# A change to a kernel

A Trainium2 kernel in raw Bass. Each change is traced through the code before it is run; then its result is given, and at the end why.

## The inputs

The reference program's inputs, by name, type and shape:

~~~text
x: float32 [8, 256, 128, 128]
L0_conv_offset_w: float32 [8, 256, 3, 3]
L0_conv_offset_b: float32 [8]
L0_conv_mod_w: float32 [4, 256, 3, 3]
L0_conv_mod_b: float32 [4]
L0_conv_kv_w: float32 [512, 256, 1, 1]
L0_conv_kv_b: float32 [512]
L0_conv_out_w: float32 [256, 256, 1, 1]
L0_conv_out_b: float32 [256]
L1_conv_weight: float32 [256, 1]
L1_conv_bias: float32 [256, 1]
~~~

## The kernel

This version passes the check below. Parts that the changes do not touch are left out, as marked.

~~~python
from contextlib import ExitStack
import concourse.bass as bass
from concourse import mybir
ALU = mybir.AluOpType
ACT = mybir.ActivationFunctionType
AX_X = mybir.AxisListType.X
F32 = mybir.dt.float32
U32 = mybir.dt.uint32
P = 128
C, H, W = 256, 128, 128
PIX = H * W
CC = C // P
G = 4
CG = C // G
NTAP = 9
NO = 3 * G
NT = NTAP * NO
NA = C + NT
ROWS = 4
BP = ROWS * W
BLOCKS = H // ROWS
PAIRS = BLOCKS // 2
NJ = ROWS * G
PATCH = 4 * CG
ENT = 2 * CG
VROWS = H
VROW = G * W * ENT
IMG = VROWS * VROW
QR = 2 * ROWS
NQ = H // QR
NH = NJ // 2
RING = 4
SHORT = 2
SAMP_FREE = 4
S0 = 4 * BP
YB = 2 * BP
NY = PIX // YB
GN1 = 8
GZ = 16
EPS_GN, EPS_Z = 1e-5, 1e-4
MAGIC = 12582912.0
def newton_factors():
    low, factors = (EPS_Z / (4 * GZ)) ** 0.5, []
    while low < 1 - 1e-9:
        f = min(2.6, 3 / (1 + low + low * low)) ** 0.5
        factors.append(f)
        low = min(f * r * (3 - (f * r) ** 2) / 2 for r in (low, 1.0))
    return factors
FACTORS = newton_factors()
def deform_zca_kernel(nc, B, x, wA, biasA, bias_off, wO, bias_o, w_z, bias_z, out):
    v2 = [nc.dram_tensor(f"v2_{j}", [IMG], F32, kind="Internal").ap() for j in range(2)]
    x1 = nc.dram_tensor("x1", [B, CC, P, PIX], F32, kind="Internal").ap()
    x_v = x.rearrange("b (c p) h w -> b p c (h w)", p=P)
    out_v = out.rearrange("b (c p) h w -> b p c (h w)", p=P)
    x1_v = x1.rearrange("b c p n -> b p c n")
    v2_flat = [v.rearrange("(a n) -> a n", a=1) for v in v2]
    v2_rows = [v.rearrange("(r x e) -> x r e", x=W, e=ENT) for v in v2]
    ctx = ExitStack()
    with ctx:
        def sb(name, shape, dt=F32):
            return ctx.enter_context(nc.sbuf_tensor(name, shape, dt))
        def ps(name):
            return ctx.enter_context(nc.psum_tensor(name, [P, 512], F32))
        def sem(name):
            return ctx.enter_context(nc.semaphore(name))
        ident = sb("ident", [P, P])
        shift = sb("shift", [P, 3, P])
        avg8 = sb("avg8", [P, P])
        same16 = sb("same16", [P, P])
        wA_sb = sb("wA_sb", [P, CC, NA])
        wO_sb = sb("wO_sb", [P, CC, C])
        biasA_sb = sb("biasA_sb", [P, NA])
        off_b = sb("off_b", [P, NO])
        bo_sb = sb("bo_sb", [P, CC])
        wz_sb = sb("wz_sb", [P, CC])
        bz_sb = sb("bz_sb", [P, CC])
        grid = sb("grid", [P, H, 2 * G])
        first_patch = sb("first_patch", [P, QR, G])
        opening = sb("opening", [P, 4, CC])
        wB = sb("wB", [P, CC, NA])
        mean_bc = sb("mean_bc", [P, CC, P])
        biasB = sb("biasB", [P, NA])
        taps = sb("taps", [P, 2, QR + 2, NT])
        index = sb("index", [P, H * G], U32)
        weight = sb("weight", [P, H * G * 4])
        xa_mem = [sb(f"xa_mem{m}", [P, CC, 2, BP]) for m in range(2)]
        vring = [sb(f"vring{m}", [P, QR + 1, G, 2, CG]) for m in range(2)]
        index_now = [sb(f"index_now{n}", [P, NJ], U32) for n in range(RING)]
        patch = [sb(f"patch{n}", [P, NJ, PATCH]) for n in range(RING)]
        samp_mem = sb("samp_mem", [P, 2, ROWS, C])
        sampT = sb("sampT", [P, CC, BP])
        xr_mem = [sb(f"xr_mem{m}", [P, CC, 2, BP]) for m in range(2)]
        x1T = sb("x1T", [P, ROWS, CC, P + 1])
        gram = sb("gram", [P, B, CC, P + 1])
        xs_mem = sb("xs_mem", [P, CC, 2, BP])
        bst = sb("bst", [P, CC, BLOCKS, 6])
        mv = sb("mv", [P, CC, 2])
        msq = sb("msq", [P, CC])
        mean_x = sb("mean_x", [P, CC])
        rstd_x = sb("rstd_x", [P, CC])
        pt = {n: sb("p_" + n, [P, QR, 2 * G]) for n in ("ix", "a", "b", "c", "m0", "m1")}
        pm = {n: sb("p_" + n, [P, QR, G]) for n in ("tm", "th", "w0", "w1", "ia")}
        xa = [[mem[:, :, j, :] for j in range(2)] for mem in xa_mem]
        xs = [xs_mem[:, :, j, :] for j in range(2)]
        xr = [[mem[:, :, j, :] for j in range(2)] for mem in xr_mem]
        samp = [samp_mem[:, j, :, :] for j in range(2)]
        small = sb("small", [P, 256 + CC * P + CC])
        psA = [ps(f"psA{i}") for i in range(2)]
        psI = ps("psI")
        psT = [ps(f"psT{i}") for i in range(2)]
        psO = [ps(f"psO{i}") for i in range(2)]
        psG = ps("psG")
        NU = 2 + NQ
        const_ld = sem("const_ld")
        consts = sem("consts")
        zeros = sem("zeros")
        passed = sem("passed")
        setup_v = sem("setup_v")
        st_ld = sem("st_ld")
        st_used = sem("st_used")
        st0_ld = [sem(f"st0_ld{j}") for j in range(2)]
        st0_used = [sem(f"st0_used{j}") for j in range(2)]
        st_v = sem("st_v")
        st_a = sem("st_a")
        xa_ld = [sem(f"xa_ld{m}") for m in range(2)]
        row_full = [[sem(f"row_full{j}{r}") for r in range(ROWS)] for j in range(2)]
        psA_free = [sem(f"psA_free{j}") for j in range(2)]
        v_row = sem("v_row")
        v_dup = sem("v_dup")
        v_st = [sem(f"v_st{m}") for m in range(2)]
        w_ready = sem("w_ready")
        psI_full = sem("psI_full")
        psI_free = sem("psI_free")
        place_v = sem("place_v")
        mod_in = sem("mod_in")
        mod_out = sem("mod_out")
        placed = sem("placed")
        index_cp = sem("index_cp")
        got = [[sem(f"got{n}{h}") for h in range(2)] for n in range(RING)]
        halved = sem("halved")
        edge = sem("edge")
        weighted = sem("weighted")
        sampled = [[sem(f"sampled{j}{h}") for h in range(2)] for j in range(2)]
        psT_full = [sem(f"psT_full{j}") for j in range(2)]
        psT_free = [sem(f"psT_free{j}") for j in range(2)]
        psO_full = [sem(f"psO_full{j}") for j in range(2)]
        psO_free = [sem(f"psO_free{j}") for j in range(2)]
        xr_ld = [sem(f"xr_ld{m}") for m in range(2)]
        x1_st = [sem(f"x1_st{m}") for m in range(2)]
        psG_full = [sem(f"psG_full{j}") for j in range(2)]
        psG_free = sem("psG_free")
        wh_v = sem("wh_v")
        wh_p = sem("wh_p")
        wh_a = sem("wh_a")
        ns_t = sem("ns_t")
        ns_zy = sem("ns_zy")
        ns_zt = sem("ns_zt")
        ns_new = sem("ns_new")
        map_v = sem("map_v")
        y_ld = [sem(f"y_ld{j}") for j in range(NY)]
        y_mm = [sem(f"y_mm{j}") for j in range(NY)]
        y_add = [sem(f"y_add{j}") for j in range(NY)]
        y_st = [sem(f"y_st{j}") for j in range(NY)]
        taps_all = taps[:, :, :, :].rearrange("p m r n -> p (m r n)")
        x1T_all = x1T[:, :, :, :].rearrange("p r c n -> p (r c n)")
        sampT_all = sampT[:, :, :].rearrange("p c n -> p (c n)")
        wB_all = wB[:, :, :].rearrange("p c n -> p (c n)")
        def area(base, at, n):
            return base[:, at:at + n]
        def alone(eng):
            eng.sem_inc(passed, 1)
        def run(eng, image, first_conv):
            image(None, None, 0)
            first_conv()
            image(None, 0, 1)
            if B > 2:
                with eng.Fori(0, B - 2) as b:
                    image(b, b + 1, b + 2)
            image(B - 2, B - 1, None)
            image(B - 1, None, None)
        def pairs(eng, pair):
            pair(0, 0, 0)
            with eng.Fori(0, PAIRS // 2 - 1) as h:
                pair(eng.snap(h * 2 + 1), 1, h)
                pair(eng.snap(h * 2 + 2), 0, eng.snap(h + 1))
            pair(PAIRS - 1, 1, PAIRS // 2 - 1)
        def ends(i):
            return isinstance(i, int) and i == 0, isinstance(i, int) and i == PAIRS - 1
        def conv_of(a, s, i, m, q):
            return (s, 0, 0, 0) if ends(i)[1] else (a, i + 1, 1 - m, q + m)
        def offsets_use(b, q, more):
            if ends(q)[1]:
                return (b + 1) * NU + (3 if more else 1)
            return b * NU + 4 + q
        xs0 = [patch[j][:, :, :].rearrange("p j e -> p (j e)").rearrange("p (c n) -> p c n", c=CC)
               for j in range(2)]
        conv_bank = {False: (*psA, *psA), True: (*psA, *psO)}
        block = ctx.enter_context(nc.Block())
        gm = area(small, 0, CC * B).rearrange("p (c b) -> p c b", b=B)
        rs = area(small, 16, CC * B).rearrange("p (c b) -> p c b", b=B)
        sums = area(small, 32, CC * B).rearrange("p (c b) -> p c b", b=B)
        st2 = area(small, 48, CC * B * 2).rearrange("p (c b k) -> p c b k", b=B, k=2)
        g_b = area(small, 80, CC * B).rearrange("p (c b) -> p c b", b=B)
        a_b = area(small, 96, CC * B).rearrange("p (c b) -> p c b", b=B)
        d_b = area(small, 112, CC * B).rearrange("p (c b) -> p c b", b=B)
        mu = area(small, 128, CC)
        gmu = area(small, 136, CC * B).rearrange("p (c b) -> p c b", b=B)
        cst = area(small, 152, CC * B).rearrange("p (c b) -> p c b", b=B)
        tr = area(small, 168, CC)
        rtr = area(small, 172, CC)
        srt = area(small, 176, CC)
        var = area(small, 184, CC * B).rearrange("p (c b) -> p c b", b=B)
        scr = area(taps_all, 0, CC * B * P).rearrange("p (c b n) -> p c b n", b=B, n=P)
        cov = area(x1T_all, 0, CC * P).rearrange("p (c n) -> p c n", n=P)
        Y = area(x1T_all, 256, CC * P).rearrange("p (c n) -> p c n", n=P)
        Z = area(x1T_all, 512, CC * P).rearrange("p (c n) -> p c n", n=P)
        T = area(x1T_all, 768, CC * P).rearrange("p (c n) -> p c n", n=P)
        rowsT = area(sampT_all, 0, CC * 4 * P).rearrange("p (c k n) -> p c k n", k=4, n=P)
        dg = area(wB_all, 0, CC * P).rearrange("p (c n) -> p c n", n=P)
        pw = area(wB_all, 256, CC * P).rearrange("p (c n) -> p c n", n=P)
        amap = area(small, 256, CC * P).rearrange("p (c n) -> p c n", n=P)
        i15 = area(wB_all, 512, P)
        cnow = area(small, 512, CC)
        y_buf = [mem[:, :, :, :].rearrange("p c j n -> p c (j n)") for mem in (*xa_mem, xs_mem)]
        y_buf += [v[:, half * ROWS:(half + 1) * ROWS, :, :, :].rearrange("p r g k e -> p (r g k e)")
# ... lines 226 to 231 left out
        P_STATS = 1
        P_ROWS = P_STATS + 1
        P_GRAM = P_ROWS + CC
        P_CROSS = P_GRAM + CC * B
        P_TRACE = P_CROSS + CC
        P_PW = P_TRACE + 1
        P_CST = P_PW + CC
        @block.sync
        def _(eng):
# ... lines 241 to 248 left out
            def pixels(b, i):
                return x_v[bass.ds(b, 1), :, :, bass.ds(eng.snap(i * (2 * BP)), 2 * BP)]\
                    .rearrange("a p c n -> (a p) c n")
            def load_s(b, i):
                src = pixels(b, i)
                eng.wait_ge(st_used, (b - 1) * PAIRS + i + 1)
                alone(eng)
                eng.dma_start(xs_mem[:, :, :, :].rearrange("p c j n -> p c (j n)"), src)\
                   .then_inc(st_ld, 16)
            def load_a(b, i, m):
                src = pixels(b, i)
                if not (isinstance(b, int) and isinstance(i, int) and b == 0 and i == 0):
                    eng.wait_ge(row_full[1][ROWS - 1], b * PAIRS + i)
                    alone(eng)
                eng.dma_start(xa_mem[m][:, :, :, :].rearrange("p c j n -> p c (j n)"), src)\
                   .then_inc(xa_ld[m], 16)
            def load_r(b, i, m, q):
                src = pixels(b, i)
                eng.wait_ge(x1_st[m], (b * (PAIRS // 2) + q) * 16 + 16)
                alone(eng)
                eng.dma_start(xr_mem[m][:, :, :, :].rearrange("p c j n -> p c (j n)"), src)\
                   .then_inc(xr_ld[m], 16)
            def image(g, a, s):
                if a is None and g is None:
                    with eng.Fori(0, PIX // S0 // 2) as i:
                        for j in range(2):
# ... lines 275 to 280 left out
                def pair(i, m, q):
                    first, last = ends(i)
                    ca, ci, cm, cq = conv_of(a, s, i, m, q)
                    if ca is not None:
                        load_a(ca, ci, cm)
                    if s is not None and first:
                        load_s(s, 0)
                    if g is not None:
                        load_r(g, i, m, q)
                    if s is not None and not last:
                        load_s(s, i + 1)
                pairs(eng, pair)
            def first_conv():
                load_a(0, 0, 0)
# ... lines 295 to 310 left out
        def _(eng):
            eng.memset(taps[:, 0, 0, :], 0.0).then_inc(setup_v, 1)
            eng.memset(x1T[:, :, :, :], 1.0).then_inc(setup_v, 1)
            eng.memset(gram[:, :, :, :], 0.0).then_inc(setup_v, 1)
            eng.memset(vring[0][:, QR, :, 0, :], 0.0).then_inc(setup_v, 1)
            eng.memset(vring[1][:, QR, :, 0, :], 0.0).then_inc(setup_v, 1)
            eng.wait_ge(consts, 11)
            eng.wait_ge(const_ld, 16 * 7)
# ... lines 319 to 325 left out
            def take_stats(b, i, j):
                eng.wait_ge(st_ld, ((b - 1) * PAIRS + i) * 16 + 16)
                for c in range(CC):
                    ins = eng.bn_stats(bst[:, c, bass.ds(i * 2 + j, 1), :]
                                       .rearrange("p a s -> p (a s)"), xs[j][:, c, :])
                if j == 1:
                    ins.then_inc(st_used, 1)
            NS = 7
            def prep(b):
                count = 0
                def step(ins):
                    nonlocal count
                    count += 1
                    ins.then_inc(st_v, 1)
                    eng.wait_ge(st_v, b * NS + count)
                first = isinstance(b, int) and b == 0
                if first:
                    for j in range(2):
                        eng.wait_ge(st0_used[j], PIX // S0 // 2 + 1)
                else:
                    eng.wait_ge(st_used, b * PAIRS + 1)
                if not isinstance(b, int):
                    alone(eng)
                for c in range(CC):
                    agg = eng.bn_aggr(mv[:, c, :], bst[:, c, :, :].rearrange("p n s -> p (n s)"))
                step(agg)
                step(eng.tensor_tensor(msq[:, :], mv[:, :, 0], mv[:, :, 0], ALU.mult))
                step(eng.tensor_tensor(mv[:, :, 1], mv[:, :, 1], msq[:, :], ALU.add))
                eng.wait_ge(psI_full, b * NU + 1)
                pg = psI[:, 0:CC * 2].rearrange("p (c k) -> p c k", k=2)
                step(eng.tensor_copy(mean_x[:, :], pg[:, :, 0]))
                step(eng.tensor_tensor(msq[:, :], mean_x[:, :], mean_x[:, :], ALU.mult))
                eng.tensor_tensor(rstd_x[:, :], pg[:, :, 1], msq[:, :], ALU.subtract)\
                   .then_inc(psI_free, 1)
                eng.wait_ge(psI_free, b * NU + 2)
                step(eng.tensor_scalar(rstd_x[:, :], rstd_x[:, :], 0.0, EPS_GN, ALU.max, ALU.add))
                eng.wait_ge(st_a, b + 1)
                step(eng.reciprocal(rstd_x[:, :], rstd_x[:, :]))
                assert count == NS
                for c in range(CC):
                    eng.tensor_scalar(wB[:, c, :], wA_sb[:, c, :], rstd_x[:, c:c + 1],
                                      None, ALU.mult).then_inc(w_ready, 1)
                    eng.tensor_copy(mean_bc[:, c, :], mean_x[:, c:c + 1].to_broadcast([P, P]))\
                       .then_inc(w_ready, 1)
                eng.wait_ge(psI_full, b * NU + 2)
                eng.tensor_tensor(biasB[:, :], biasA_sb[:, :], psI[:, 0:NA], ALU.subtract)\
                   .then_inc(psI_free, 1)
                eng.wait_ge(psI_free, b * NU + 3)
            def conv_out(b, i, m, q, j, rows, wide):
                top = ends(i)[0]
                for r in rows:
                    k, row = r % 2, j * ROWS + r
                    eng.wait_ge(row_full[j][r], b * PAIRS + i + 2)
                    if row == 0:
                        eng.wait_ge(v_st[m], (b * (PAIRS // 2) + q) * 16 + 16)
                    if row == QR - 1:
                        eng.wait_ge(v_dup, (b * PAIRS + i) * 5 + 2)
                    dst = vring[m][:, row + 1, :, 0, :]
                    bank = conv_bank[wide][r]
                    eng.tensor_tensor(dst, bank[:, 0:C].rearrange("p (g e) -> p g e", g=G),
                                      biasB[:, 0:C].rearrange("p (g e) -> p g e", g=G), ALU.add)\
                       .then_inc(v_row, 1)
                    if row == 0 and top:
                        eng.memset(taps[:, 1 - m, QR + 1, :], 0.0)
                        eng.memset(taps[:, m, 0, :], 0.0)
                    elif row == 0:
                        eng.tensor_tensor(taps[:, 1 - m, QR + 1, :], bank[:, C:NA], biasB[:, C:NA],
                                          ALU.add)
                    elif row == QR - 1:
                        eng.tensor_tensor(taps[:, 1 - m, 0, :], bank[:, C:NA], biasB[:, C:NA],
                                          ALU.add)
                    eng.tensor_tensor(taps[:, m, row + 1, :], bank[:, C:NA], biasB[:, C:NA], ALU.add)\
                       .then_inc(psA_free[k], 1)
            NV = 18
            def place(b, q, more):
                ix, a, bb, cc, m0, m1 = (pt[n][:, :, :] for n in ("ix", "a", "b", "c", "m0", "m1"))
                tm, th, w0, w1, ia = (pm[n][:, :, :] for n in ("tm", "th", "w0", "w1", "ia"))
                pq = psI[:, 0:QR * NO].rearrange("p (r o) -> p r o", o=NO)
                base = (b * NQ + q) * NV
                use = offsets_use(b, q, more)
                count = 0
                def step(ins):
                    nonlocal count
                    count += 1
                    ins.then_inc(place_v, 1)
                    return base + count
                eng.wait_ge(psI_full, use)
                eng.tensor_tensor(tm, pq[:, :, 2 * G:NO],
                                  off_b[:, 2 * G:NO].unsqueeze(1).to_broadcast([P, QR, G]),
                                  ALU.add).then_inc(mod_in, 1)
                eng.tensor_tensor(a, pq[:, :, 0:2 * G], grid[:, bass.ds(q * QR, QR), :],
                                  ALU.add).then_inc(psI_free, 1)
                eng.wait_ge(psI_free, use + 1)
                position = step(eng.tensor_scalar(ix, a, W / (W - 1.0), 0.5, ALU.mult,
                                                  ALU.subtract))
                eng.wait_ge(place_v, position)
                low = step(eng.tensor_scalar(a, ix, 0.5, 0.0, ALU.subtract, ALU.max))
                eng.wait_ge(place_v, low)
                high = step(eng.tensor_scalar(a, a, W - 2.0, MAGIC, ALU.min, ALU.add))
                eng.wait_ge(place_v, high)
                corner = step(eng.tensor_scalar(a, a, MAGIC, None, ALU.subtract))
                eng.wait_ge(place_v, corner)
                distance = step(eng.tensor_tensor(ix, ix, a, ALU.subtract))
                column = step(eng.scalar_tensor_tensor(ia, a[:, :, 0:G], float(ENT),
                                                       first_patch[:, :, :], ALU.mult, ALU.add))
                eng.wait_ge(place_v, distance)
                right = step(eng.tensor_scalar(bb, ix, -1.0, 1.0, ALU.mult, ALU.add))
                right1 = step(eng.tensor_scalar(cc, ix, -1.0, 2.0, ALU.mult, ALU.add))
                eng.wait_ge(place_v, column)
                step(eng.scalar_tensor_tensor(
                    index[:, bass.ds(q * (QR * G), QR * G)].rearrange("p (r g) -> p r g", g=G),
                    a[:, :, G:2 * G], float(VROW), ia, ALU.mult, ALU.add))
                eng.wait_ge(place_v, right)
                step(eng.scalar_tensor_tensor(m0, ix, 1.0, bb, ALU.add, ALU.min))
                eng.wait_ge(place_v, right1)
                hats = step(eng.tensor_tensor(m1, ix, cc, ALU.min))
                eng.wait_ge(mod_out, b * NQ + q + 1)
                factor = step(eng.tensor_scalar(th, th, 1.0, None, ALU.add))
                eng.wait_ge(place_v, hats)
                eng.wait_ge(place_v, factor)
                step(eng.scalar_tensor_tensor(w0, m0[:, :, G:2 * G], 0.0, th, ALU.max, ALU.mult))
                rows = step(eng.scalar_tensor_tensor(w1, m1[:, :, G:2 * G], 0.0, th, ALU.max,
                                                     ALU.mult))
                eng.wait_ge(place_v, rows)
                wv = weight[:, bass.ds(q * (QR * G * 4), QR * G * 4)]\
                    .rearrange("p (r g k) -> p r g k", g=G, k=4)
                for k, (mx, wy) in enumerate(((m0, w0), (m0, w1), (m1, w0), (m1, w1))):
                    stored = step(eng.scalar_tensor_tensor(wv[:, :, :, k], mx[:, :, 0:G], 0.0, wy,
                                                           ALU.max, ALU.mult))
                eng.wait_ge(place_v, stored)
                assert count == NV
                eng.sem_inc(placed, 1)
# ... lines 458 to 481 left out
            def residual(b, i, m, q, j):
                eng.wait_ge(xr_ld[m], (b * (PAIRS // 2) + q) * 16 + 16)
                for o in range(CC):
                    eng.wait_ge(psO_full[o], (b * PAIRS + i) * 2 + j + 2)
                    eng.scalar_tensor_tensor(xr[m][j][:, o, :], psO[o][:, :], bo_sb[:, o:o + 1],
                                             xr[m][j][:, o, :], ALU.add, ALU.add)\
                       .then_inc(psO_free[o], 1)
            def gram_add(b, i):
                eng.wait_ge(psG_full[1], b * PAIRS + i + 2)
                eng.wait_ge(psG_free, b * PAIRS + i + 1)
                gb = gram[:, bass.ds(b, 1), :, :].rearrange("p a c n -> p (a c n)")
                eng.tensor_tensor(gb, gb, psG[:, 0:CC * (P + 1)], ALU.add).then_inc(psG_free, 1)
            def image(g, a, s):
                if a is None and g is None:
                    with eng.Fori(0, PIX // S0 // 2) as i:
                        for j in range(2):
                            eng.wait_ge(st0_ld[j], i * 16 + 16)
                            for c in range(CC):
                                for n in range(S0 // BP):
                                    at = (i * 2 + j) * (S0 // BP) + n
                                    ins = eng.bn_stats(bst[:, c, bass.ds(at, 1), :]
                                                       .rearrange("p a s -> p (a s)"),
                                                       xs0[j][:, c, n * BP:(n + 1) * BP])
                            ins.then_inc(st0_used[j], 1)
                    return
                def pair(i, m, q):
                    first, last = ends(i)
                    ca, ci, cm, cq = conv_of(a, s, i, m, q)
                    prepare = last and ca is not None
                    if last and a is not None and s is None:
                        eng.memset(taps[:, m, QR + 1, :], 0.0).then_inc(edge, 1)
                    for j in range(2):
                        if ca is not None and not (prepare and j == 0):
                            conv_out(ca, ci, cm, cq, j, (0, 1), g is None)
                        if g is not None:
                            sample(g, i, m, q, j, 0)
                            sample(g, i, m, q, j, 1)
                        if s is not None and first:
                            take_stats(s, j, 0)
                            take_stats(s, j, 1)
                        elif s is not None and not last:
                            take_stats(s, i + 1, j)
                        if ca is not None and not (prepare and j == 0):
                            conv_out(ca, ci, cm, cq, j, (2, 3), g is None)
                        if a is not None and j == 1:
                            place(a, i, s is not None)
                        if g is not None:
                            if j == 1:
                                residual(g, i, m, q, 0)
                                if not first:
                                    gram_add(g, i - 1)
                            elif not first:
                                residual(g, i - 1, 1 - m, q - 1 + m, 1)
                        if prepare and j == 0:
                            prep(ca)
                            conv_out(ca, ci, cm, cq, j, range(ROWS), g is None)
                pairs(eng, pair)
                if g is not None:
                    residual(g, PAIRS - 1, 1, PAIRS // 2 - 1, 1)
                    gram_add(g, PAIRS - 1)
            def first_conv():
                prep(0)
                eng.sem_inc(psI_free, 1)
                for j in range(2):
                    conv_out(0, 0, 0, 0, j, range(ROWS), True)
            run(eng, image, first_conv)
            done = 0
            def step(ins):
                nonlocal done
                done += 1
                ins.then_inc(wh_v, 1)
                eng.wait_ge(wh_v, done)
            eng.wait_ge(psG_free, B * PAIRS + 1)
            step(eng.tensor_copy(sums, gram[:, :, :, P:P + 1].rearrange("p b c n -> p c (b n)")))
            step(eng.tensor_scalar(st2[:, :, :, 0], sums, 1.0 / PIX, None, ALU.mult))
            for c in range(CC):
                step(eng.tensor_tensor(scr[:, c, :, :], gram[:, :, c, 0:P],
                                       ident[:, :].unsqueeze(1).to_broadcast([P, B, P]), ALU.mult))
            step(eng.tensor_reduce(var, scr, AX_X, ALU.add))
            step(eng.tensor_scalar(st2[:, :, :, 1], var, 1.0 / PIX, None, ALU.mult))
            mark["w_channels"] = done
            eng.wait_ge(wh_p, P_STATS)
            pg = psI[:, 0:CC * B * 2].rearrange("p (c b k) -> p c b k", b=B, k=2)
            step(eng.tensor_copy(gm, pg[:, :, :, 0]))
            step(eng.tensor_tensor(var, gm, gm, ALU.mult))
            step(eng.tensor_tensor(var, pg[:, :, :, 1], var, ALU.subtract))
            step(eng.tensor_scalar(var, var, 0.0, EPS_GN, ALU.max, ALU.add))
            mark["w_variance"] = done
            eng.wait_ge(wh_a, 1)
            step(eng.reciprocal(rs, var))
            step(eng.tensor_tensor(g_b, gm, rs, ALU.mult))
            step(eng.tensor_tensor(a_b, sums, rs, ALU.mult))
            step(eng.scalar_tensor_tensor(d_b, g_b, float(PIX), a_b, ALU.mult, ALU.subtract))
# ... lines 575 to 590 left out
            for c in range(CC):
                for b in range(B):
                    n = c * B + b
                    eng.wait_ge(wh_p, P_GRAM + n)
                    if b == 0:
                        step(eng.tensor_scalar(cov[:, c, :], psA[n % 2][:, 0:P], rs[:, c, b:b + 1],
                                               None, ALU.mult))
                    else:
                        step(eng.scalar_tensor_tensor(cov[:, c, :], psA[n % 2][:, 0:P],
                                                      rs[:, c, b:b + 1], cov[:, c, :],
# ... lines 601 to 663 left out
        def _(eng):
            for free in (st_used, *st0_used, *row_full[0], *row_full[1], *psO_free,
                         *psO_full, *psG_full, psG_free, *psA_free, psI_free, v_dup, *y_add):
                eng.sem_inc(free, 1)
            for free in (*sampled[0], *sampled[1]):
# ... lines 669 to 671 left out
            eng.memset(ident[:, :], 0.0).then_inc(zeros, 1)
            eng.memset(shift[:, :, :], 0.0).then_inc(zeros, 1)
            eng.memset(avg8[:, :], 1.0 / GN1).then_inc(zeros, 1)
            eng.memset(same16[:, :], 1.0).then_inc(zeros, 1)
# ... lines 676 to 678 left out
            for d in range(3):
                eng.affine_select(out=shift[:, d, :], in_=shift[:, d, :], compare_op=ALU.not_equal,
                                  fill=1.0, base=1 - d, pattern=[[-1, P]],
                                  channel_multiplier=1).then_inc(consts, 1)
# ... lines 683 to 695 left out
            eng.iota(grid[:, :, G:2 * G], pattern=[[1, H], [0, G]], base=0, channel_multiplier=0,
                     allow_small_or_imprecise_dtypes=True).then_inc(consts, 1)
            eng.iota(first_patch[:, :, :], pattern=[[0, QR], [1, G]], base=G, channel_multiplier=0,
                     allow_small_or_imprecise_dtypes=True).then_inc(consts, 1)
            def gather(b, k, i, m, j):
                n = 2 * m + j
                eng.wait_ge(sampled[j][1], b * PAIRS + i + 1)
                eng.wait_ge(index_cp, (b * PAIRS + i) * 2 + j + 1)
                alone(eng)
                for t in range(NJ):
                    eng.indirect_dma_start(
                        out=patch[n][:, t, :], out_offset=None, in_=v2_flat[k],
                        in_offset=bass.IndirectOffsetOnAxis(ap=index_now[n][:, t:t + 1], axis=1),
                    ).then_inc(got[n][t // NH], 16)
# ... lines 710 to 757 left out
                       .then_inc(ns_zt, 1)
            eng.wait_ge(wh_v, mark["w_root_of_cov"])
            for c in range(CC):
                eng.matmul(psA[c][:, 0:P], Z[:, c, :], dg[:, c, :], start=True, stop=True)\
                   .then_inc(wh_p, 1)
            eng.wait_ge(wh_v, mark["w_pw"])
            for c in range(CC):
                eng.matmul(psG[:, c * B:(c + 1) * B], pw[:, c, :], gmu[:, c, :],
                           start=True, stop=True).then_inc(wh_p, 1)
        @block.tensor
        def _(eng):
            eng.wait_ge(consts, 11)
            eng.wait_ge(const_ld, 16 * 7)
            def prep(b):
                eng.wait_ge(st_v, b * 7 + 3)
                eng.wait_ge(psI_free, b * NU + 1)
                eng.matmul(psI[:, 0:CC * 2], avg8[:, :], mv[:, :, :].rearrange("p c k -> p (c k)"),
                           start=True, stop=True).then_inc(psI_full, 1)
                eng.wait_ge(w_ready, (b + 1) * 4)
                eng.wait_ge(psI_free, b * NU + 2)
                for c in range(CC):
                    mm = eng.matmul(psI[:, 0:NA], mean_bc[:, c, :], wB[:, c, :],
                                    start=(c == 0), stop=(c == CC - 1))
                mm.then_inc(psI_full, 1)
            def conv_rows(b, i, m, q, j, rows, wide):
                if j == 0 and 0 in rows:
                    eng.wait_ge(xa_ld[m], (b * (PAIRS // 2) + q) * 16 + 16)
                for r in rows:
                    k = r % 2
                    free = (b * PAIRS + i) * 4 + 2 * j + r // 2 + (0 if wide else 1)
                    if not (isinstance(free, int) and free == 0):
                        eng.wait_ge(psA_free[k], free)
                    for c in range(CC):
                        mm = eng.matmul(conv_bank[wide][r][:, 0:NA], xa[m][j][:, c, r * W:(r + 1) * W],
                                        wB[:, c, :], start=(c == 0), stop=(c == CC - 1))
                    mm.then_inc(row_full[j][r], 1)
            def offsets(b, q, m, more):
                bottom = ends(q)[1] and not more
                for k in range(2):
                    eng.wait_ge(psA_free[k], (b * PAIRS + q) * 4 + (5 if bottom else 7))
                if bottom:
                    eng.wait_ge(edge, 1)
                eng.wait_ge(psI_free, offsets_use(b, q, more))
                for t in range(NTAP):
                    dy, dx = t // 3, t % 3
                    mm = eng.matmul(psI[:, 0:QR * NO].rearrange("p (r o) -> p r o", o=NO),
                                    shift[:, dx, :],
                                    taps[:, m, dy:dy + QR, t * NO:(t + 1) * NO],
                                    start=(t == 0), stop=(t == NTAP - 1))
                mm.then_inc(psI_full, 1)
            def turn_samples(b, i, j):
                for h in range(2):
                    eng.wait_ge(sampled[j][h], b * PAIRS + i + 3)
                for c in range(CC):
                    eng.wait_ge(psT_free[c], (b * PAIRS + i) * 4 + 2 * j + SAMP_FREE)
                    for r in range(ROWS):
                        mm = eng.transpose(psT[c][:, r * W:(r + 1) * W],
                                           samp[j][:, r, c * P:(c + 1) * P], ident[:, :])
                    mm.then_inc(psT_full[c], 1)
            def out_conv(b, i, j):
                for h in range(CC):
                    eng.wait_ge(psT_free[h], (b * PAIRS + i) * 4 + 2 * j + SAMP_FREE + 1)
                for o in range(CC):
                    eng.wait_ge(psO_free[o], (b * PAIRS + i) * 2 + j + 1)
                    for h in range(CC):
                        mm = eng.matmul(psO[o][:, :], wO_sb[:, h, o * P:(o + 1) * P],
                                        sampT[:, h, :], start=(h == 0), stop=(h == CC - 1))
                    mm.then_inc(psO_full[o], 1)
            def turn_x1(b, i, m, j):
                for o in range(CC):
                    eng.wait_ge(psO_free[o], (b * PAIRS + i) * 2 + j + 2)
                for h in range(2):
                    eng.wait_ge(psT_free[h], (b * PAIRS + i) * 4 + 2 * j + SAMP_FREE + 1)
                    for r in range(2):
                        for c in range(CC):
                            at = (r * CC + c) * P
                            row = 2 * h + r
                            mm = eng.transpose(psT[h][:, at:at + P],
                                               xr[m][j][:, c, row * W:(row + 1) * W], ident[:, :])
                    mm.then_inc(psT_full[h], 1)
            def gram_block(b, i, j):
                opens, closes = j == 0, j == 1
                for h in range(2):
                    eng.wait_ge(psT_free[h], (b * PAIRS + i) * 4 + 2 * j + SAMP_FREE + 2)
                if opens:
                    eng.wait_ge(psG_free, b * PAIRS + i + 1)
                for c in range(CC):
                    for r in range(ROWS):
                        mm = eng.matmul(psG[:, c * (P + 1):(c + 1) * (P + 1)], x1T[:, r, c, 0:P],
                                        x1T[:, r, c, :], start=(opens and c == 0 and r == 0),
                                        stop=(closes and c == CC - 1 and r == ROWS - 1))
                mm.then_inc(psG_full[j], 1)
            def image(g, a, s):
                if a is None and g is None:
                    return
                def pair(i, m, q):
                    first, last = ends(i)
                    ca, ci, cm, cq = conv_of(a, s, i, m, q)
                    prepare = last and ca is not None
                    for j in range(2):
                        def conv(rows):
                            if ca is not None:
                                conv_rows(ca, ci, cm, cq, j, rows, g is None)
                        def before(part):
                            if j == 1:
                                part(g, i, 0)
                            elif not first:
                                part(g, i - 1, 1)
                        def twice_before(part, *ring):
                            if not first:
                                part(g, i - 1, *ring, j)
                        if g is None:
                            if prepare and j == 0:
                                prep(ca)
                            if j == 0:
                                conv(range(ROWS))
                            else:
                                conv((0, 1, 2))
                                offsets(a, i, m, s is not None)
                                conv((3,))
                        else:
                            alongside = not (prepare and j == 0)
                            if alongside:
                                conv((0, 1))
                            twice_before(turn_x1, 1 - m)
                            if alongside:
                                conv((2,))
                            if a is not None and j == 1:
                                offsets(a, i, m, s is not None)
                            if alongside:
                                conv((3,))
                            before(turn_samples)
                            twice_before(gram_block)
                            before(out_conv)
                            if not alongside:
                                prep(ca)
                                conv(range(ROWS))
                pairs(eng, pair)
                if g is not None:
                    turn_x1(g, PAIRS - 1, 1, 0)
                    turn_samples(g, PAIRS - 1, 1)
                    gram_block(g, PAIRS - 1, 0)
                    out_conv(g, PAIRS - 1, 1)
                    turn_x1(g, PAIRS - 1, 1, 1)
                    gram_block(g, PAIRS - 1, 1)
            def first_conv():
                prep(0)
                eng.wait_ge(psI_free, 3)
                eng.sem_inc(psI_full, 1)
                for j in range(2):
                    conv_rows(0, 0, 0, 0, j, range(ROWS), True)
            run(eng, image, first_conv)
            whiten_tensor(eng)
            with eng.Fori(0, B) as b:
                eng.wait_ge(map_v, (b + 1) * (2 * CC))
                alone(eng)
                for j in range(NY):
                    eng.wait_ge(y_ld[j], b * 16 + 16)
                    if j < 2:
                        eng.wait_ge(y_add[j + NY - 2], b + 1)
                    else:
                        eng.wait_ge(y_add[j - 2], b + 2)
                    for k in range(CC * YB // 512):
                        c, at = k // (YB // 512), k % (YB // 512) * 512
                        mm = eng.matmul(y_bank[j % 2][k][:, :], amap[:, c, :],
# ... lines 923 to 925 left out
        def _(eng):
            def root(b):
                eng.wait_ge(st_v, b * 7 + 6)
                eng.activation(rstd_x[:, :], rstd_x[:, :], ACT.Sqrt).then_inc(st_a, 1)
            def dup(b, i, m, j, rows):
                low = j * ROWS + rows[0]
                eng.wait_ge(v_row, (b * PAIRS + i) * QR + low + len(rows))
                if low == 0:
                    eng.activation(vring[m][:, 0, :, 0, :], vring[1 - m][:, QR, :, 0, :], ACT.Copy)\
                       .then_inc(v_dup, 1)
                eng.activation(vring[m][:, low:low + len(rows), :, 1, :],
                               vring[m][:, low + 1:low + len(rows) + 1, :, 0, :], ACT.Copy)\
                   .then_inc(v_dup, 1)
            def v_store(b, k, i, m):
                row = eng.snap(i * (2 * NJ))
                eng.wait_ge(v_dup, (b * PAIRS + i) * 5 + 6)
                eng.dma_start(v2_rows[k][:, bass.ds(row, 2 * NJ), :],
                              vring[m][:, 0:QR, :, :, :].rearrange("p r g k e -> p (r g) (k e)"))\
                   .then_inc(v_st[m], 16)
            def samples_out(b, i, j):
                eng.wait_ge(psO_full[CC - 1], (b * PAIRS + i) * 2 + j + 1)
                for h in range(CC):
                    eng.wait_ge(psT_full[h], (b * PAIRS + i) * 4 + 2 * j + 1)
                    eng.activation(sampT[:, h, :], psT[h][:, :], ACT.Copy).then_inc(psT_free[h], 1)
            def x1_store(b, i, m):
                at = eng.snap(i * (2 * BP))
                bb = eng.snap(b) if not isinstance(b, int) else b
                for o in range(CC):
                    eng.wait_ge(psO_free[o], (b * PAIRS + i) * 2 + 3)
                eng.dma_start(x1_v[bass.ds(bb, 1), :, :, bass.ds(at, 2 * BP)]
                              .rearrange("a p c n -> (a p) c n"),
                              xr_mem[m][:, :, :, :].rearrange("p c j n -> p c (j n)"))\
                   .then_inc(x1_st[m], 16)
            def x1_out(b, i, j):
                eng.wait_ge(psG_full[1 - j], b * PAIRS + i + j + 1)
                for h in range(2):
                    eng.wait_ge(psT_full[h], (b * PAIRS + i) * 4 + 2 * j + 2)
                    eng.activation(x1T[:, 2 * h:2 * h + 2, :, 0:P].rearrange("p r c n -> p (r c) n"),
                                   psT[h][:, :].rearrange("p (q n) -> p q n", n=P), ACT.Copy)\
                       .then_inc(psT_free[h], 1)
            def indices(b, i, m, j):
                n = 2 * m + j
                eng.wait_ge(sampled[j][1], b * PAIRS + i + 1)
                eng.wait_ge(placed, b * NQ + i + 1)
                eng.activation(index_now[n][:, :], index[:, bass.ds((i * 2 + j) * NJ, NJ)], ACT.Copy)\
                   .then_inc(index_cp, 1)
            def modulation(b, q):
                eng.wait_ge(mod_in, b * NQ + q + 1)
                eng.activation(pm["th"][:, :, :], pm["tm"][:, :, :], ACT.Tanh).then_inc(mod_out, 1)
            def image(g, a, s, k):
                def pair(i, m, q):
                    first, last = ends(i)
                    ca, ci, cm, cq = conv_of(a, s, i, m, q)
                    prepare = last and ca is not None
                    for j in range(2):
                        if not last:
                            if g is not None:
                                indices(g, i + 1, 1 - m, j)
                        elif a is not None:
                            indices(a, 0, 0, j)
                        if ca is not None and not (prepare and j == 0):
                            dup(ca, ci, cm, j, (0, 1))
                        if g is not None:
# ... lines 989 to 994 left out
                            elif not first:
                                samples_out(g, i - 1, 1)
                        if prepare and j == 0:
                            root(ca)
                            dup(ca, ci, cm, j, (0, 1))
                        if ca is not None:
                            dup(ca, ci, cm, j, (2, 3))
                            if j == 1:
                                v_store(ca, 1 - k if last else k, ci, cm)
                        if a is not None and j == 1:
                            modulation(a, i)
                pairs(eng, pair)
# ... lines 1007 to 1033 left out
def kernel(x, L0_conv_offset_w, L0_conv_offset_b, L0_conv_mod_w, L0_conv_mod_b, L0_conv_kv_w,
# ... lines 1035 to 1039 left out
    B = x.shape[0]
# ... lines 1041 to 1044 left out
    kv_b = np.asarray(L0_conv_kv_b)[C:][perm]
    taps = np.concatenate([np.asarray(L0_conv_offset_w)[order], np.asarray(L0_conv_mod_w)])
    off_b = np.concatenate([np.asarray(L0_conv_offset_b)[order], np.asarray(L0_conv_mod_b)])
    arrays = {
        "x_dram": arr(x),
        "wA_dram": arr(np.concatenate([kv_w.T, taps.transpose(1, 2, 3, 0).reshape(C, NT)], 1)),
        "biasA_dram": arr(np.concatenate([kv_b, np.zeros(NT, kv_b.dtype)])),
        "bias_off_dram": arr(off_b),
        "wO_dram": arr(np.asarray(L0_conv_out_w)[:, :, 0, 0].T[perm]),
# ... lines 1054 to 1058 left out
    args = [nc.dram_tensor(n, a.shape, mybir.dt.from_np(a.dtype), kind="ExternalInput").ap()
            for n, a in arrays.items()]
    out = nc.dram_tensor("out_dram", x.shape, F32, kind="ExternalOutput").ap()
# ... lines 1062 to 1065 left out
~~~

## The check

Each version is built for the chip and then run in the instruction-level simulator with its race detector on. The run must end, and the outputs must be finite and agree with the reference within bounds. A version can fail by a data race, a semaphore race, a deadlock, NaN or inf, wrong values, a read of memory that it has not written, or a refusal by the build. The simulator fills memory that was never written with NaN and refuses most reads of bytes that still belong to an earlier tile.

## Change 1, to the kernel above

~~~diff
--- before.py
+++ after.py
@@ -81,6 +81,7 @@
         mean_bc = sb("mean_bc", [P, CC, P])
         biasB = sb("biasB", [P, NA])
         taps = sb("taps", [P, 2, QR + 2, NT])
+        tsum = sb("tsum", [P, QR, 3 * NO])
         index = sb("index", [P, H * G], U32)
         weight = sb("weight", [P, H * G * 4])
         xa_mem = [sb(f"xa_mem{m}", [P, CC, 2, BP]) for m in range(2)]
@@ -104,7 +105,6 @@
         xs = [xs_mem[:, :, j, :] for j in range(2)]
         xr = [[mem[:, :, j, :] for j in range(2)] for mem in xr_mem]
         samp = [samp_mem[:, j, :, :] for j in range(2)]
-        small = sb("small", [P, 256 + CC * P + CC])
         psA = [ps(f"psA{i}") for i in range(2)]
         psI = ps("psI")
         psT = [ps(f"psT{i}") for i in range(2)]
@@ -139,6 +139,7 @@
         got = [[sem(f"got{n}{h}") for h in range(2)] for n in range(RING)]
         halved = sem("halved")
         edge = sem("edge")
+        summed = sem("summed")
         weighted = sem("weighted")
         sampled = [[sem(f"sampled{j}{h}") for h in range(2)] for j in range(2)]
         psT_full = [sem(f"psT_full{j}") for j in range(2)]
@@ -161,6 +162,7 @@
         y_mm = [sem(f"y_mm{j}") for j in range(NY)]
         y_add = [sem(f"y_add{j}") for j in range(NY)]
         y_st = [sem(f"y_st{j}") for j in range(NY)]
+        small = samp_mem[:, :, :, :].rearrange("p j r n -> p (j r n)")
         taps_all = taps[:, :, :, :].rearrange("p m r n -> p (m r n)")
         x1T_all = x1T[:, :, :, :].rearrange("p r c n -> p (r c n)")
         sampT_all = sampT[:, :, :].rearrange("p c n -> p (c n)")
@@ -396,6 +398,17 @@
                                           ALU.add)
                     eng.tensor_tensor(taps[:, m, row + 1, :], bank[:, C:NA], biasB[:, C:NA], ALU.add)\
                        .then_inc(psA_free[k], 1)
+            def sum_taps(b, q, m, more):
+                bottom = ends(q)[1] and not more
+                for k in range(2):
+                    eng.wait_ge(psA_free[k], (b * PAIRS + q) * 4 + (5 if bottom else 7))
+                if bottom:
+                    eng.wait_ge(edge, 1)
+                eng.tensor_tensor(tsum[:, :, :], taps[:, m, 0:QR, 0:3 * NO],
+                                  taps[:, m, 1:QR + 1, 3 * NO:6 * NO], ALU.add).then_inc(summed, 1)
+                eng.wait_ge(summed, (b * NQ + q) * 2 + 1)
+                eng.tensor_tensor(tsum[:, :, :], tsum[:, :, :], taps[:, m, 2:QR + 2, 6 * NO:NT],
+                                  ALU.add).then_inc(summed, 1)
             NV = 18
             def place(b, q, more):
                 ix, a, bb, cc, m0, m1 = (pt[n][:, :, :] for n in ("ix", "a", "b", "c", "m0", "m1"))
@@ -525,6 +538,8 @@
                             conv_out(ca, ci, cm, cq, j, (2, 3), g is None)
                         if a is not None and j == 1:
                             place(a, i, s is not None)
+                        if a is not None and j == 0 and not prepare:
+                            sum_taps(a, i, m, s is not None)
                         if g is not None:
                             if j == 1:
                                 residual(g, i, m, q, 0)
@@ -535,6 +550,8 @@
                         if prepare and j == 0:
                             prep(ca)
                             conv_out(ca, ci, cm, cq, j, range(ROWS), g is None)
+                            if a is not None:
+                                sum_taps(a, i, m, s is not None)
                 pairs(eng, pair)
                 if g is not None:
                     residual(g, PAIRS - 1, 1, PAIRS // 2 - 1, 1)
@@ -791,19 +808,13 @@
                         mm = eng.matmul(conv_bank[wide][r][:, 0:NA], xa[m][j][:, c, r * W:(r + 1) * W],
                                         wB[:, c, :], start=(c == 0), stop=(c == CC - 1))
                     mm.then_inc(row_full[j][r], 1)
-            def offsets(b, q, m, more):
-                bottom = ends(q)[1] and not more
-                for k in range(2):
-                    eng.wait_ge(psA_free[k], (b * PAIRS + q) * 4 + (5 if bottom else 7))
-                if bottom:
-                    eng.wait_ge(edge, 1)
+            def offsets(b, q, more):
+                eng.wait_ge(summed, (b * NQ + q) * 2 + 2)
                 eng.wait_ge(psI_free, offsets_use(b, q, more))
-                for t in range(NTAP):
-                    dy, dx = t // 3, t % 3
+                for dx in range(3):
                     mm = eng.matmul(psI[:, 0:QR * NO].rearrange("p (r o) -> p r o", o=NO),
-                                    shift[:, dx, :],
-                                    taps[:, m, dy:dy + QR, t * NO:(t + 1) * NO],
-                                    start=(t == 0), stop=(t == NTAP - 1))
+                                    shift[:, dx, :], tsum[:, :, dx * NO:(dx + 1) * NO],
+                                    start=(dx == 0), stop=(dx == 2))
                 mm.then_inc(psI_full, 1)
             def turn_samples(b, i, j):
                 for h in range(2):
@@ -873,7 +884,7 @@
                                 conv(range(ROWS))
                             else:
                                 conv((0, 1, 2))
-                                offsets(a, i, m, s is not None)
+                                offsets(a, i, s is not None)
                                 conv((3,))
                         else:
                             alongside = not (prepare and j == 0)
@@ -883,7 +894,7 @@
                             if alongside:
                                 conv((2,))
                             if a is not None and j == 1:
-                                offsets(a, i, m, s is not None)
+                                offsets(a, i, s is not None)
                             if alongside:
                                 conv((3,))
                             before(turn_samples)
~~~

### Trace

1. The diff, in order.
- `tsum` is added, [P, 8, 36] F32, 1152 bytes per partition.
- The allocation of `small` (514 F32, 2056 bytes) is removed.
- Semaphore `summed` is added.
- `small` becomes a flat view of `samp_mem` (2 x 4 x 256 = 2048 F32).
- Vector gains `sum_taps`: it waits on `psA_free` and `edge`, reads `taps`, writes `tsum` and increments `summed` twice.
- Vector calls it at j == 0 after `conv_out`, or after `prep` and `conv_out` when `prepare` holds.
- `offsets` on PE loses its `psA_free` and `edge` waits, gains a `summed` wait, and runs 3 matmuls instead of 9.
- Two call sites drop `m`.

2. Space. The `small` areas reach CC*B = 16 elements each, so B is at most 8. With B = 8 the printed allocations before the change come to about 212192 bytes, near the limit of about 208 KiB. The change subtracts 2056 and adds 1152, so the total falls by 904. One more semaphore makes about 140 of the 256 on the core, of which some are reserved. Space cannot be a new fault.

3. Arithmetic. Old tap t = 3*dy + dx reads `taps[:, m, dy:dy + QR, t * NO:(t + 1) * NO]` under `shift[:, dx, :]`. The new first add takes rows 0:8, columns 0:36 (dy = 0) with rows 1:9, columns 36:72 (dy = 1). The second takes rows 2:10, columns 72:108 (dy = 2). Column block dx of `tsum` holds the three taps with that dx. Since the shift depends on dx alone, the sum over matmuls is the same apart from rounding. Shapes: rhs [P, 8, 12], output [P, 8, 12], 96 columns in one bank; `start` at dx 0, `stop` at dx 2. The adds are F32, SBUF to SBUF, all starting at partition 0, and legal on Vector.

4. Can Vector wait for its own future increments? `psA_free[k]` starts at 1 from the Pool block, and each `conv_out` over four rows adds 2 per k. Let N = b*16 + q.
- b = 0, q = 0: `first_conv` does pair 0 (4 increments), then j = 0 of pair 1 adds 2, giving 7. The wait is 0*4 + 7 = 7.
- Middle, q = 7: pairs 0..7 give 32, plus 2, plus 1 = 35. The wait is 28 + 7 = 35.
- q = 15 with more: 16 pairs give 64, `conv_out` of the next image's pair 0 at j = 0 adds 2, plus 1 = 67. The wait is 60 + 7 = 67, and this call stands after that `conv_out`.
- q = 15 without more: 64 + 1 = 65, the wait is 60 + 5 = 65 relative to the image's base. `edge` comes from the memset at the head of the same pair.
Each wait equals exactly the increments already issued, so none waits on itself, and no other set of increments can meet it.

5. `summed`. `(b * NQ + q) * 2` with NQ = PAIRS = 16. First sum: wait 1 after the first add, PE waits 2. Second: 3 and 4. Last of image 0: 31 and 32; first of image 1: 33 and 34. Every image with `a` calls it exactly once per pair: either j == 0 and not `prepare`, or the `prepare` branch. The last image with a conv (s None) has ca None at its last pair, so `prepare` is false and the first call is taken. The counts hold.

6. Is every read of `taps` in `sum_taps` behind a completed write? The Trainium skill's VectorE page says that a same-engine read after write is not safe without a semaphore. The lower halo `taps[:, 1 - m, QR + 1, :]` of pair i is written in row 0 of pair i+1 without its own increment, but the following add to `taps[:, m, row + 1, :]` increments `psA_free[0]` from a strict FIFO. The waits for k = 0 and 1 cover it. In the `prepare` case cm = 0, so the memset of `taps[:, 1, QR + 1, :]` hits the buffer that m = 1 reads. The upper halo comes from row 7 of the previous pair or the top memset, both older. The in-place second add waits on `summed` for the first.

7. Can `taps[m]` be overwritten too early? PE no longer reads `taps`. The next write to buffer m is row 7 at j = 1 (`taps[:, 1 - m, 0, :]` as `conv_out` names it), issued on Vector after `sum_taps`. The second add does not read row 0, and the first add has been waited for. Rows 1..8 are written one pair later, behind many waits. This closes.

8. Can `tsum` be overwritten while PE reads it? The matmuls of pair i run at j = 1. Vector runs `place(a, i, ...)` at j = 1 with `eng.wait_ge(psI_full, use)`, which the last of the three matmuls increments, and only then comes the next `sum_taps`. For q = 15 with more, use = (b+1)*18 + 3: with b = 0 that is 21, after prep's 19 and 20. For b = 1, q = 0 it is 22. So the read is finished before the rewrite across the image boundary too.

9. Deadlock between PE and Vector? With g None, PE does conv rows 0..3 at j = 0, then (0, 1, 2) at j = 1, then `offsets`. `sum_taps` needs only j = 0 conversions. With g present, it stands before `residual(g, i - 1, ...)`, so it does not wait for `out_conv`. In the `prepare` case PE does prep and four rows at j = 0, Vector follows, and `offsets` comes afterwards. `place` waits for `offsets`, which waits for an earlier Vector instruction. No cycle.

10. Waits removed from PE. The `psA_free` wait might also have protected the wide banks in psO. Non-wide conv for b = 1, i = 1, row 0 waits free = 17*4 + 1 = 69, which is 1 + 17*4, every earlier increment; row 1 does the same for k = 1. Those cover the Vector reads of psO rows before `out_conv`. Also, `summed` + 2 follows Vector's own `psA_free` waits, so it subsumes what was removed.

11. `small` over `samp_mem`. The first printed write is `sums`, after `eng.wait_ge(psG_free, B * PAIRS + 1)`. The last `gram_add` waits for `psG_full[1]`, incremented by `gram_block(g, PAIRS - 1, 1)`, which follows `turn_samples(g, PAIRS - 1, 1)` on PE, where MATMULs complete in program order. `turn_samples` had waited for `sampled[j][h]`, so sample writes are finished as well. All `small` areas fit: `amap` ends at 512, `cnow` at 514 of 2048. No printed use of `small` precedes that point.

12. Does the output phase reuse `samp_mem`? Y, Z, T and cov lie in x1T, `rowsT` in sampT, dg and pw in wB, scr in taps. The printed `y_buf` entries name xa_mem, xs_mem and vring. NY = 16 needs more buffers, and the rest of `y_buf` is left out. A `samp_mem` entry there would overwrite `amap`, but no printed line shows one. `scr` over `taps` is now a Vector write after Vector reads, already waited.

13. Forecast. Counts, halo ordering, the `tsum` rewrite and the removed waits all close on printed lines. The riskiest new access is the placement of `amap` and the statistics in `samp_mem`; its start is closed by `eng.wait_ge(psG_free, B * PAIRS + 1)`, and its later life depends partly on unseen buffer choices. The version is expected to pass.

Verdict before the run: it passes the check (chance of passing: 83 in 100).

### Result

The version passed the check. It also gave the right result on a Trainium2 chip.

## Why change 1 passed

A near version was refused by the build:

~~~text
AssertionError: ran out of SBUF while allocating tensor small (dt.float32[128, 514]); need 2056B, have 1344B (base=228000, top=229344)
  line 1073, in kernel: deform_zca_kernel(nc, B, *args, out)
  line 108, in deform_zca_kernel: small = sb("small", [P, 256 + CC * P + CC])
  line 61, in sb: return ctx.enter_context(nc.sbuf_tensor(name, shape, dt))
~~~

From that version to this one:

~~~diff
--- before.py
+++ after.py
@@ -106,5 +106,4 @@
         xr = [[mem[:, :, j, :] for j in range(2)] for mem in xr_mem]
         samp = [samp_mem[:, j, :, :] for j in range(2)]
-        small = sb("small", [P, 256 + CC * P + CC])
         psA = [ps(f"psA{i}") for i in range(2)]
         psI = ps("psI")
@@ -164,4 +163,5 @@
         y_add = [sem(f"y_add{j}") for j in range(NY)]
         y_st = [sem(f"y_st{j}") for j in range(NY)]
+        small = samp_mem[:, :, :, :].rearrange("p j r n -> p (j r n)")
         taps_all = taps[:, :, :, :].rearrange("p m r n -> p (m r n)")
         x1T_all = x1T[:, :, :, :].rearrange("p r c n -> p (r c n)")
~~~

The tightest place is SBUF. `tsum` is [P, 8, 36] F32, 1152 bytes per partition. The near version kept `small = sb("small", [P, 256 + CC * P + CC])` beside it and was refused: "need 2056B, have 1344B". Without `tsum` the same point would have had 1344 + 1152 = 2496 bytes, enough for 2056, so the kernel before the change fits. The only differing lines drop that allocation and make `small` a view of `samp_mem`, 2048 F32 for the 514 needed. The rule is the allocator's limit, given by the message.

The view is safe only if sampling is over before `small` is written. Vector first waits `eng.wait_ge(psG_free, B * PAIRS + 1)`. That follows the last `gram_add`, hence `gram_block(g, PAIRS - 1, 1)`, which PE issues after the last `turn_samples`; the PSUM page of the Trainium skill says that matmuls complete in program order.

The new sums hold too. Vector's `psA_free` waits, 7 at first and 35 at q = 7, equal the increments already issued. `eng.wait_ge(summed, (b * NQ + q) * 2 + 2)` gives PE a finished `tsum`, and `place`'s wait on `psI_full` keeps the next sum from overwriting it. Dropping any of these waits: not run.

The trace in hindsight. Steps 2 and 11 decided it: the total shrinks by 904 bytes, and `small` is written only after sampling ends. One figure is slightly off. Step 2 says "about 212192"; the printed tensors with B = 8 add up to 212184 before padding. Its conclusion stands, though it did not show that keeping both tensors would overflow: 212184 + 1152 = 213336, above its limit of about 208 KiB. The semaphore, halo and `tsum` counts of steps 4 to 8 recount correctly. Step 9 passed over `sample`, whose definition is left out. Its sentence that `sum_taps` stands before `residual(g, i - 1, ...)` fails in the `prepare` case with `g` present, where Vector runs that `residual` first. No cycle follows, since PE issues the `out_conv` it waits for before `prep(ca)` and waits for `summed` only at j == 1. Step 12 rested on the left-out rest of `y_buf`; the check and the right result on the chip settle the doubt about `amap` being overwritten there.

To carry over. When a change adds an SBUF tensor to a nearly full kernel and makes another tensor a view of an older buffer, add the bytes with and without the aliasing, then find the wait that puts the older buffer's last reader before the view's first write.
